# A change to a kernel

A Trainium2 kernel in Tile. Each change is traced through the code before it is run; then its result is given, and at the end why.

## The inputs

The reference program's inputs, by name, type and shape:

~~~text
x: float32 [1, 256, 64, 64]
L0_conv_Wq: float32 [256, 256]
L0_conv_Wk: float32 [256, 256]
L0_conv_Wv: float32 [256, 256]
L0_conv_Wout: float32 [256, 768]
L0_conv_bout: float32 [256]
L1_conv_w_in: float32 [256, 256]
L1_conv_b_in: float32 [256]
L1_conv_dw_w: float32 [256, 1, 3, 3]
L1_conv_dw_b: float32 [256]
L1_conv_ln_g: float32 [256]
L1_conv_ln_b: float32 [256]
L1_conv_w_off: float32 [256, 144]
L1_conv_b_off: float32 [144]
L1_conv_w_mask: float32 [256, 72]
L1_conv_b_mask: float32 [72]
L1_conv_w_out: float32 [256, 256]
L1_conv_b_out: float32 [256]
L1_conv_bn_g: float32 [256]
L1_conv_bn_b: float32 [256]
L1_conv_bn_mean: float32 [256]
L1_conv_bn_var: float32 [256]
L2_attn_wq_w: float32 [256, 256]
L2_attn_wq_b: float32 [256]
L2_attn_wk_w: float32 [256, 256]
L2_attn_wk_b: float32 [256]
L2_attn_wv_w: float32 [256, 256]
L2_attn_wv_b: float32 [256]
L2_attn_wo_w: float32 [256, 256]
L2_attn_wo_b: float32 [256]
L2_attn_wg_w: float32 [1, 1024]
L2_attn_wg_b: float32 [1]
L2_attn_kv_norm_scale: float32 [1, 8, 1, 32, 32]
L2_attn_qk_norm_scale: float32 [1, 8, 1]
L2_ffn_router_w: float32 [8, 256]
L2_ffn_w1: float32 [8, 256, 256]
L2_ffn_b1: float32 [8, 256]
L2_ffn_w2: float32 [8, 256, 256]
L2_ffn_b2: float32 [8, 256]
L3_attn_Wq: float32 [256, 256]
L3_attn_bq: float32 [256]
L3_attn_Wk: float32 [256, 256]
L3_attn_bk: float32 [256]
L3_attn_Wv: float32 [256, 256]
L3_attn_bv: float32 [256]
L3_ffn_Wg: float32 [256, 8]
L3_ffn_bg: float32 [8]
L3_ffn_W1: float32 [8, 256, 1024]
L3_ffn_b1: float32 [8, 1024]
L3_ffn_W2: float32 [8, 1024, 256]
L3_ffn_b2: float32 [8, 256]
~~~

## The kernel

This version passes the check below. Parts that the changes do not touch are left out, as marked.

~~~python
from contextlib import ExitStack
import numpy as np
import concourse.bass as bass
import concourse.tile as tile
from concourse import mybir
from concourse.ap import dram_disjoint_views
from concourse.masks import make_identity
F32 = mybir.dt.float32
BF16 = mybir.dt.bfloat16
I32 = mybir.dt.int32
AF = mybir.ActivationFunctionType
ALU = mybir.AluOpType
AX = mybir.AxisListType
PSUM = bass.MemoryType.PSUM
DRAM = bass.MemoryType.DRAM
P = 128
C = 256
HW = 64
N = HW * HW
NT = N // P
NB = 512
NBLK = N // NB
TPB = NB // P
NH = 8
D = C // NH
NE = 8
# ... lines 27 to 43 left out
CX = C + 4
# ... lines 45 to 70 left out
class Net:
    def __init__(self, tc, A):
        self.tc, self.nc, self.A = tc, tc.nc, A
        self.w = {}
        self.r = {}
    def constants(self, pool):
        nc = self.nc
        self.ident = pool.tile([P, P], F32, tag="ident", name="ident")
# ... lines 79 to 107 left out
        for name, at in PR.items():
            if lo <= at.start and at.stop <= hi:
                self.r[name] = pr[:, at.start - lo : at.stop - lo]
    def par(self, name, i=0, n=1):
        at = PP[name].start + i
        return self.pp[:, at : at + n]
# ... lines 114 to 162 left out
    def norm_parts(self, pool, x, out, eps, on_act):
# ... lines 164 to 166 left out
        room = lambda nm, *more: pool.tile([P, TPB] + list(more), F32, tag=nm, name=nm)[:, :n]
# ... lines 168 to 247 left out
            at = tmp.tile([P, 10 * TR], F32, tag="at", name="m_at", bufs=2)[:, : n * w].rearrange("p (n w) -> p n w", n=n)
# ... lines 249 to 286 left out
        for to, of in ((0, 0), (6, 4)):
            nc.gpsimd.tensor_copy(M[16][:, :, to : to + 2], bc(M[32][:, 1, of : of + 2], 1, 3))
        return M
    def layer0(self, xc, x, xd, done):
        nc, tc = self.nc, self.tc
        mom = self.mom
        with tc.tile_pool(name="l0", bufs=1) as pool, tc.tile_pool(name="l0d", bufs=1, space=DRAM) as dpool:
# ... lines 294 to 306 left out
            ):
# ... lines 308 to 311 left out
                with tc.tile_pool(name="l0m", bufs=1) as tmp, tc.manual_schedule(engines={ET.DVE, ET.Pool, ET.Activation}):
# ... lines 313 to 316 left out
                    T = tpool.tile([P, HW + 1, HW + 1], F32, tag="T", name="l0_T")
# ... lines 318 to 369 left out
    def channels0(self, hf, y, dst, nb, base, ps, also=None):
# ... lines 371 to 378 left out
    def prep0(self, hf, y, q, k, v, vd, recd, T, sums, pool, wp, ps, rest, lead):
# ... lines 380 to 383 left out
        add = lambda o, a: nc.vector.tensor_tensor(o, o, a, ALU.add)
# ... lines 385 to 401 left out
        def keys(nb):
            kt4 = wp.tile([P, TPB, P], F32, tag="kt", name="l0_kt")
            ss = wp.tile([P, TPB, 4], F32, tag="ss", name="l0_ss")
            sq = wp.tile([P, TPB, 4, D], F32, tag="sq", name="l0_sq", bufs=1)
            cols = slice(hf * 2 * P, (hf + 1) * 2 * P)
            ps_v = []
            for i in range(0, TPB, 2):
# ... lines 409 to 415 left out
                nc.scalar.activation(sq[:, i : i + 2], ps_v[-1], AF.Square)
            nc.vector.tensor_reduce(ss, sq, AX.X, ALU.add)
# ... lines 418 to 420 left out
        def values(nb, kt4, ss, ps_v):
            ts = slice(nb * TPB, (nb + 1) * TPB)
            vb = wp.tile([P, TPB, P], F32, tag="vb", name="l0_vb") if v is None else v[:, ts, :]
            nc.vector.reciprocal(ss, ss)
            for i, p in zip(range(0, TPB, 2), ps_v):
                vs = vb[:, i : i + 2, :].rearrange("p t (h c) -> p t h c", c=D)
                nc.vector.tensor_mul(vs, p, bc(ss[:, i : i + 2], 3, D))
            nc.sync.dma_start(out=vd[ts].rearrange("t p c -> p t c"), in_=vb)
            return kt4, vb
# ... lines 430 to 465 left out
        for nb in range(NBLK):
# ... lines 467 to 472 left out
            vals = values(nb, *got)
# ... lines 474 to 485 left out
    def sums0(self, pool, fard, neard):
        nc = self.nc
        plus = lambda o, a, b: nc.vector.tensor_tensor(o, a, b, ALU.add)
        def of(hf):
            S = pool.tile([P, NBLK, NU, D], F32, tag="S", name="l0_S")
# ... lines 491 to 520 left out
    def half0(self, hf, q, k, v, vt, fard, neard, od, recd, M, bd, x, xd, st, vpool, wp, ps, go, more, done):
# ... lines 522 to 560 left out
        for I in range(NBLK):
            rows_of = lambda part, got={}, I=I: lambda accs: self.out_rows(hf, I, accs, got.get("o"), rcp[I], x, xd, st, wp, ps, part)
# ... lines 563 to 619 left out
    def region0(self, full, jobs, wp, ps, after, before=None):
# ... lines 621 to 624 left out
        heads = [(pair, j, slice((2 * pair + j) * D, (2 * pair + j + 1) * D)) for j in range(2) for pair in range(2)]
        def first(i):
# ... lines 627 to 629 left out
            for z, (key, _, qs, m) in enumerate(pieces):
                at = sum(p[3] for p in pieces[:z])
                for pair, j, hp in heads:
# ... lines 633 to 656 left out
        def second(i, sms):
            pieces, _, subs = jobs[i]
            if i == 0:
                if before is not None:
                    before()
                for nm, (wide, fs) in full.items():
                    accs[nm] = ps.tile([P, NB], F32, tag="ab" if nm in "ab" else "cx", name=f"l0_{nm}_ps")
                    for n, (b, qs, at) in enumerate(fs):
                        for _, _, hp in heads:
                            nc.tensor.matmul(accs[nm][hp, at * wide : (at + 1) * wide], b[:, hp], qs, start=(n == 0), stop=False)
            for nm, wide, z, t, at, step, of, skip in subs:
# ... lines 668 to 675 left out
                for lo, hi in runs:
                    for pair, j, hp in heads:
# ... lines 678 to 690 left out
    def out_rows(self, hf, I, accs, o64, rcp, x, xd, st, wp, ps, part):
        nc, w = self.nc, self.w
        if part == 0:
# ... lines 694 to 701 left out
        if part == 0:
# ... lines 703 to 710 left out
        def project(m):
            def go():
                p = ps.tile([P, NB], F32, tag="cx", name="l0_x_ps")
                self.mm(p, [(w["w_out0"][:, wi * 2 + hf, m * P : (m + 1) * P], o[:, wi, :]) for wi in range(3)])
                pv = p.rearrange("p (u r c) -> p u r c", u=NU, r=TR)
                xv = xs[:, m, :].rearrange("p (r u c) -> p u r c", r=TR, u=NU)
                nc.vector.tensor_add(xv, xv, pv)
                if hf == 1:
                    nc.vector.bn_stats(st[m][:, I, :], xs[:, m, :])
                if m == 1:
                    nc.sync.dma_start(out=xd.rearrange("m p n -> p m n")[:, :, cols], in_=xs)
            return go
        self.later += [lambda: None, project(0), project(1)]
    def bn(self, pool):
        nc = self.nc
        bn_s = self.rstd(pool, self.par("bn_var", 0, 2), 1e-5, "bn_s")
        nc.vector.tensor_mul(bn_s, bn_s, self.par("bn_g", 0, 2))
        bn_t = pool.tile([P, 2], F32, tag="bn_t", name="bn_t")
        nc.vector.tensor_sub(bn_t, self.par("b_out", 0, 2), self.par("bn_mean", 0, 2))
        nc.vector.tensor_mul(bn_t, bn_t, bn_s)
        nc.vector.tensor_add(bn_t, bn_t, self.par("bn_b", 0, 2))
        return bn_s, bn_t
    def layer1(self, t, xd):
        nc, tc = self.nc, self.tc
        with tc.tile_pool(name="l1", bufs=1) as pool:
# ... lines 736 to 740 left out
            with tc.tile_pool(name="l1g", bufs=3) as gpool:
                mean, r = self.group_scale(gpool, self.mom)
                nc.vector.tensor_sub(mean, mean, self.par("bout0", 0, 2))
# ... lines 744 to 763 left out
    def layer1_near(self, y, t, xd, pool, dpool, wp, ps):
# ... lines 765 to 769 left out
        for at in (0, VW - 2):
# ... lines 771 to 773 left out
        def values(b):
            vs = wp.tile([P, TPB, C], F32, tag="vs", name="l1_v", bufs=2)
            for i in range(0, TPB, 2):
                p = ps.tile([P, 2, C], F32, tag="acc", name="l1_v_ps", bufs=2)
                for j in range(2):
                    r = b * TPB + i + j
                    for kt in range(2):
                        for h in range(2):
                            nc.tensor.matmul(p[h * HW : (h + 1) * HW, j, :], y[:, kt, h, r + 1, 1 : HW + 1],
                                             w["w_in1"][:, kt, :], start=(kt == 0), stop=(kt == 1))
                nc.vector.tensor_add(vs[:, i : i + 2, :], p, bc(self.row("b_in"), 1, 2))
            for h in range(2):
                r0 = HH * h + b * TPB + 2
                nc.sync.dma_start(out=vt[2 : HW + 2, r0 : r0 + TPB, :], in_=vs[h * HW : (h + 1) * HW])
# ... lines 788 to 798 left out
        with self.tc.manual_schedule(engines={mybir.EngineType.PE}):
            om, wg = {}, {}
            om[0], todo = offsets(0)
            for b in range(NBLK):
                values(b)
# ... lines 804 to 834 left out
        nc.vector.tensor_reduce(low, spare, AX.X, ALU.min)
        nc.vector.tensor_single_scalar(self.flags[:, 0:1], low, 0.0, ALU.is_lt)
    def near_offsets(self, b, y, wp, ps):
# ... lines 838 to 843 left out
        def tap(m, tap):
# ... lines 845 to 849 left out
            if tap == 0:
                nc.scalar.activation(s, src, AF.Identity, bias=self.par("dw_b", m), scale=self.par("dw_w", m * PT))
            else:
                nc.scalar.activation(s, src, AF.Identity, scale=self.par("dw_w", m * PT + tap))
            for r in range(R):
                nc.tensor.matmul(f[r // 2][:, r % 2, m * P : (m + 1) * P], s[:, r], self.ident, is_transpose=True,
# ... lines 856 to 867 left out
        def turn(i):
            fT.append(wp.tile([P, 2, 2, P], F32, tag="fT", name="fT"))
            p = ps.tile([P, 2, 2, P], F32, tag="c", name="l1_c_ps")
            for j in range(2):
                for kt in range(2):
                    nc.tensor.transpose(p[:, kt, j, :], n[i][:, j, kt * P : (kt + 1) * P], self.ident)
            for kt in range(2):
                nc.scalar.activation(fT[i][:, kt], p[:, kt], AF.Gelu, bias=self.par("ln_b", kt), scale=self.par("ln_g", kt))
        def project(i):
            p = ps.tile([P, 2, 3 * GP], F32, tag="m", name="om_ps")
            for j in range(2):
                self.mm(p[:, j, :], [(fT[i][:, kt, j, :], w["w_om1p"][:, kt, :]) for kt in range(2)])
            nc.vector.tensor_add(om[:, 2 * i : 2 * i + 2, :], p, bc(self.row("b_omp"), 1, 2))
        call = lambda g, *a: lambda: g(*a)
        todo = [(k // 2, call(tap, k // PT, k % PT)) for k in range(2 * PT)]
        return om, todo + [(9, norm), (15, call(turn, 0)), (16, call(turn, 1)), (18, call(project, 0)), (19, call(project, 1))]
    def near_weights(self, b, om, spare, wp):
# ... lines 885 to 895 left out
        def powers():
            nc.vector.tensor_reduce(mx, ev, AX.X, ALU.max)
            nc.gpsimd.tensor_tensor(e, e, bc(mx, 2, PT), ALU.subtract)
            nc.scalar.activation(e, e, AF.Exp)
        def hats():
# ... lines 901 to 904 left out
            nc.scalar.activation(hat[:, 1], hat[:, 1], AF.Identity, scale=-1.0, bias=self.one[:, 0:1])
            nc.vector.tensor_reduce(spare[:, b : b + 1], hat[:, 1].rearrange("p r q -> p (r q)"), AX.X, ALU.min)
        def shares():
            nc.vector.tensor_reduce(mx, ev, AX.X, ALU.add)
            nc.vector.reciprocal(mx, mx)
            nc.gpsimd.tensor_tensor(e, e, bc(mx, 2, PT), ALU.mult)
        def across():
            nc.gpsimd.tensor_tensor(ax, hx, bc(om[:, :, 2 * GP :], 2, 3), ALU.mult)
        def columns(kx):
# ... lines 914 to 918 left out
            if kx:
                part = tx[:, :, kx : kx + 2].rearrange("p r d e q -> p r (d e q)")
                nc.gpsimd.tensor_tensor(part, part, tmp.rearrange("p r d e q -> p r (d e q)"), ALU.add)
# ... lines 922 to 931 left out
        todo = [(0, powers), (1, hats), (2, shares), (4, across)] + [(6 + 2 * kx, call(columns, kx)) for kx in range(3)]
        return wg, todo + [(11 + dy, call(rows, dy)) for dy in range(5)]
    def near_products(self, b, xd, t, wg, vks, chunk, bn_s, bn_t, wp, ps):
# ... lines 935 to 937 left out
        held = {}
        def start(i):
            if i == 0:
                for m in range(2):
                    nc.scalar.dma_start(out=sx[:, m], in_=xd[m].rearrange("p (h r x) -> p h r x", h=2, x=HW)[:, :, b * R : (b + 1) * R])
                    nc.scalar.activation(sx[:, m], sx[:, m], AF.Identity, bias=self.par("bout0", m))
            if 2 * b + i + 3 < 2 * NBLK + 2:
                chunk(2 * b + i + 3)
            held["w"] = ps.tile([P, 2, 5, 5, NH], F32, tag="w", name="l1_w_ps")
            nc.scalar.copy(held["w"].rearrange("p r a b g -> p (r a b g)"), wg[:, 2 * i : 2 * i + 2].rearrange("p r a b g -> p (r a b g)"))
            held["acc"] = ps.tile([P, 2, 2, P], F32, tag="acc", name="l1_acc_ps", bufs=2)
        def unit(r, dy):
# ... lines 950 to 952 left out
            acc, at = held["acc"], r + dy
            vk = vks[2 * b + at // 2][:, :, at % 2, :].rearrange("p d (g c) -> p d g c", c=D)
            if dy == 0:
                vk4 = vks[2 * b + (r + 4) // 2][:, :, r % 2, :].rearrange("p d (g c) -> p d g c", c=D)
                held["pr4"] = wp.tile([P, 5, NH, D], F32, tag="pr4", name="l1_pr4", bufs=1)
                nc.gpsimd.tensor_tensor(held["pr4"], vk4, bc(wg[:, r, 4], 3, D), ALU.mult)
            if dy == 4:
                pr = held["pr4"]
            else:
                pr = wp.tile([P, 5, NH, D], F32, tag="pr", name="l1_pr", bufs=3)
                nc.vector.tensor_tensor(pr, vk, bc(held["w"][:, j, dy], 3, D), ALU.mult)
            pf = pr.rearrange("p d g c -> p d (g c)")
            for dx in range(5):
                for m in range(2):
                    nc.tensor.matmul(acc[:, m, j, :], pf[:, dx, m * P : (m + 1) * P], self.ident, is_transpose=True,
# ... lines 968 to 973 left out
            return [None] + [(lambda m: lambda: project(i, aT, m))(m) for m in range(2)]
        def project(i, aT, m):
            o = ps.tile([P, 2, 2, HW], F32, tag="o", name="l1_o_ps")
            self.mm(o.rearrange("p j h x -> p (j h x)"), [(w["w_out1"][:, kt, m * P : (m + 1) * P], aT[:, kt, :]) for kt in range(2)])
            sl = wp.tile([P, 2, 2, HW], F32, tag="sl", name="sl")
            nc.scalar.activation(sl, o, AF.Silu, bias=bn_t[:, m : m + 1], scale=bn_s[:, m : m + 1])
            xs = sx[:, m, :, 2 * i : 2 * i + 2].rearrange("p h r x -> p r h x")
            nc.vector.tensor_add(xs, xs, sl)
        def tokens(h):
            p = ps.tile([P, 2, 2, P], F32, tag="c", name="l1_t_ps")
            for i in range(2):
                for m in range(2):
                    nc.tensor.transpose(p[:, i, m, :], sx[:, m, h, 2 * i : 2 * i + 2], self.ident)
# ... lines 987 to 1015 left out
                        ps = ps_t.tile([P, 2, C], F32, tag="ps", name="pt_ps")
# ... lines 1017 to 1033 left out
    def deform(self, xc, ypad, table, pool):
# ... lines 1035 to 1037 left out
        for m in range(2):
            for tap in range(PT):
                nc.gpsimd.tensor_scalar(diag[:, m, tap, :], self.ident, self.par("dw_w", m * PT + tap), None, ALU.mult)
        base_i = pool.tile([P, 2, T4, NH, PT], I32, tag="base_i", name="base_i")
        for a in range(2):
            part = base_i[a * HW : (a + 1) * HW]
            for i in range(T4):
                nc.gpsimd.iota(part[:, 0, i], pattern=[[0, NH], [1, 3], [0, 3]], base=0, channel_multiplier=1)
                nc.gpsimd.iota(part[:, 1, i], pattern=[[0, NH], [0, 3], [1, 3]], base=2 * i + a, channel_multiplier=0)
# ... lines 1047 to 1057 left out
        ):
            for b in range(NBLK):
                fc = wp.tile([P, 2, NB], F32, tag="fc", name="fc")
                for m in range(2):
# ... lines 1062 to 1064 left out
                    nc.scalar.activation(fc[:, m, :], f_ps.rearrange("p a b -> p (a b)"), AF.Identity, bias=self.par("dw_b", m))
# ... lines 1066 to 1093 left out
                at = wp.tile([P, T4, GP], F32, tag="at", name="at")
# ... lines 1095 to 1099 left out
                nc.vector.tensor_reduce(mx, e, AX.X, ALU.max)
# ... lines 1101 to 1103 left out
                nc.vector.tensor_reduce(mx, sm, AX.X, ALU.add)
# ... lines 1105 to 1116 left out
                for i in range(T4):
                    for g in range(0, NH, 2):
# ... lines 1119 to 1127 left out
                        nc.vector.tensor_reduce(acc[:, i, g * D : (g + 2) * D].rearrange("p (g c) -> p g c", c=D),
                                                sv.rearrange("p (g r) c -> p g c r", g=2), AX.X, ALU.add)
                aT = wp.tile([P, 2, NB], F32, tag="fT", name="aT")
                self.to_channels(ps, "tr", acc, aT)
                for m in range(2):
# ... lines 1133 to 1135 left out
                    nc.scalar.activation(sl, o_ps, AF.Silu, bias=bn_t[:, m : m + 1], scale=bn_s[:, m : m + 1])
                    xs = xc[:, m, b * NB : (b + 1) * NB]
                    nc.vector.tensor_add(xs, xs, sl)
    def to_tokens(self, ps_pool, tag, src, dst):
        nc = self.nc
        for i in range(dst.shape[1]):
            ps = ps_pool.tile([P, C], F32, tag=tag, name="tok_ps")
            for m in range(2):
                nc.tensor.transpose(ps[:, m * P : (m + 1) * P], src[:, m, i * P : (i + 1) * P], self.ident)
# ... lines 1145 to 1158 left out
    def attn2(self, t, S):
        nc, tc = self.nc, self.tc
        with tc.tile_pool(name="a2", bufs=1) as pool:
            A = {}
            A["qk"] = pool.tile([P, NT, 2 * C], F32, tag="qk", name="a2_qk")
            A["v"] = pool.tile([P, NT, C], F32, tag="v", name="a2_v")
            A["vT"] = pool.tile([P, 2, N], F32, tag="vT", name="a2_vT")
            for nm in ("sim", "gate", "fac"):
                A[nm] = pool.tile([P, 2, NT // 2, NH], F32, tag=nm, name=f"a2_{nm}")
            tri = self.triangle(pool)
            wg_bd = pool.tile([P, 2, P], F32, tag="wg_bd", name="wg_bd")
            self.kv_blocks(pool, None, wg_bd)
            ked = pool.tile([P, 2, D], F32, tag="ked", name="a2_ked")
            nc.sync.dma_start(out=ked, in_=self.A["kvn_ed"].rearrange("(m p d) -> p m d", p=P, d=D))
# ... lines 1173 to 1185 stand in the diff
            with (
                left,
                tc.tile_pool(name="a2x", bufs=2) as wp,
                tc.tile_pool(name="a2x_ps", bufs=1, space=PSUM) as ps,
            ):
                bank = lambda few=False: ps.tile([P, TPB * NE if few else NB], F32, tag="few" if few else "r", name="f_r_ps")
                def route(t0, T):
                    n = A["qk"][:, t0 : t0 + T, :].rearrange("p t c -> p (t c)")[:, : T * CX]
                    nT = A["v"][:, t0 : t0 + T, :].rearrange("p t c -> p (t c)").rearrange("p (a n) -> p a n", a=2)
# ... lines 1195 to 1202 left out
    def kv_blocks(self, pool, kv_bd, wg_bd):
        nc, A = self.nc, self.A
# ... lines 1205 to 1209 left out
        nc.gpsimd.memset(wg_bd, 0.0)
        if kv_bd is not None:
            nc.gpsimd.memset(kv_bd, 0.0)
        for h in range(4):
            hp = slice(h * D, (h + 1) * D)
            if kv_bd is not None:
                nc.vector.tensor_copy(kv_bd[hp, :, hp], kvd[hp])
            nc.vector.tensor_mul(wg_bd[hp, :, hp], kvd[hp], bc(wg[hp], 1, 2))
    def triangle(self, pool):
        nc = self.nc
        tri = pool.tile([P, P], F32, tag="tri", name="tri", bufs=1)
        nc.gpsimd.memset(tri, 1.0)
# ... lines 1222 to 1228 stand in the diff
        by_tile = lambda x: x.rearrange("p (s a) h -> p s a h", a=2)
        tiles = lambda b: slice(b * TPB, (b + 1) * TPB)
        of = lambda nm, b: A[nm].rearrange("p a s h -> p s a h")[:, 2 * b : 2 * b + 2]
        q, k, v = (lambda b: A["qk"][:, tiles(b), 0:C]), (lambda b: A["qk"][:, tiles(b), C:]), (lambda b: A["v"][:, tiles(b), :])
        vT = lambda b: A["vT"][:, :, b * NB : (b + 1) * NB]
        room = lambda nm: wp.tile([P, TPB, C], F32, tag=nm, name="a2_" + nm, bufs=1)
        few = ps.tile([P, 2, 4, TPB, NH], F32, tag="few", name="a2_few", bufs=1)
        qk_bias = wp.tile([P, 2 * C], F32, tag="qk_bias", name="a2_qk_bias", bufs=1)
        nc.scalar.dma_start(out=qk_bias, in_=self.A["pr"][PR["b_qkv2"].start :][: 2 * C].partition_broadcast(P))
        held = {}
        def of_block(b):
            if b not in held:
                rows = []
                held[b] = {"rows": rows, "few": few[:, b % 2]}
                held[b].update(zip(("stats", "root", "scales", "apply"), self.norm_parts(wp, t[:, tiles(b), :], rows, 1e-5, True)))
            return held[b]
        def turn(b):
            h = held[b]
            h["nT"] = wp.tile([P, 2, NB], F32, tag="nT", name="a2_nT", bufs=2)
            for m in range(2):
                p = ps.tile([P, NB], F32, tag="a", name="tr_ps")
                for i in range(TPB):
                    nc.tensor.transpose(p[:, i * P : (i + 1) * P], h["rows"][i][:, m * P : (m + 1) * P], self.ident)
# ... lines 1252 to 1275 stand in the diff
                self.mm(p, [(held[b]["nT"][:, kt, i * P : (i + 1) * P], w["w_qkv2"][:, kt, : 2 * C]) for kt in range(2)])
                nc.vector.tensor_add(A["qk"][:, b * TPB + i, :], p, qk_bias)
        def squares(b):
            held[b]["ksq"] = room("u")
            nc.scalar.activation(held[b]["ksq"], k(b), AF.Square)
        def across(b, half):
            h = held[b]
            if half == 0:
# ... lines 1284 to 1289 stand in the diff
            nc.vector.tensor_scalar_max(h["few"][:, 0:2], h["few"][:, 0:2], 1e-24)
            h["kl"] = wp.tile([P, TPB, NH], F32, tag="kl", name="a2_kl", bufs=2)
            nc.scalar.activation(h["few"][:, 0], h["few"][:, 0], AF.Sqrt)
            nc.scalar.activation(h["kl"], h["few"][:, 1], AF.Sqrt)
        def sims(b):
            h = held[b]
            nc.vector.tensor_reduce(h["few"][:, 2], heads(h["dot"]), AX.X, ALU.add)
            nc.vector.tensor_tensor(of("sim", b), by_tile(h["few"][:, 2]), bc(bc(self.row("qk_scale"), 1, 2), 1, 2), ALU.mult)
        def inverse(b):
            h = held[b]
            h["r"] = wp.tile([P, TPB, NH], F32, tag="r", name="a2_r", bufs=2)
            nc.vector.tensor_mul(h["few"][:, 0], h["few"][:, 0], h["kl"])
            nc.vector.reciprocal(h["r"], h["few"][:, 0])
        def mixes(b):
            h = held[b]
            h["u"] = room("u")
            for i in range(0, TPB, 2):
                p = ps.tile([P, 2, 2, P], F32, tag="u", name="a2_u_ps")
                for j in range(2):
                    for m in range(2):
                        self.mm(p[:, j, m, :], [(vT(b)[:, m, (i + j) * P : (i + j + 1) * P], wg_bd[:, m, :])])
                nc.vector.tensor_mul(h["u"][:, i : i + 2, :], p.rearrange("p t m c -> p t (m c)"), k(b)[:, i : i + 2, :])
        def mixed(b):
            nc.vector.tensor_reduce(held[b]["few"][:, 3], heads(held[b]["u"]), AX.X, ALU.add)
        def gates(b):
            h = held[b]
            g, r = h["few"][:, 3], h["r"]
            nc.vector.tensor_mul(g, g, r)
            up = wp.tile([P, TPB, NH], F32, tag="up", name="a2_up", bufs=2)
            nc.vector.tensor_scalar(up, g, self.row("wg_b"), 0.0, ALU.add, ALU.max)
            nc.vector.scalar_tensor_tensor(g, g, self.row("wg_b"), up, ALU.add, ALU.mult)
            nc.vector.tensor_scalar_add(of("gate", b), by_tile(g), 1e-5)
            gr = wp.tile([P, TPB, NH], F32, tag="gr", name="a2_gr", bufs=2)
            nc.vector.scalar_tensor_tensor(gr, g, 1e-5, r, ALU.add, ALU.mult)
            nc.gpsimd.tensor_tensor(heads(k(b)), heads(k(b)), bc(gr, 3, D), ALU.mult)
        def bias(b):
            nc.gpsimd.tensor_tensor(t[:, tiles(b), :], t[:, tiles(b), :], bc(self.row("wo_b"), 1, TPB), ALU.add)
        def norm(b):
            n = room("n")
            held[b]["rows"] += [n[:, i, :] for i in range(TPB)]
            held[b]["scales"]()
            held[b]["apply"]()
        with self.tc.manual_schedule(engines={ET.PE, ET.DVE, ET.Activation, ET.Pool}):
            for b in range(2):
                of_block(b)["stats"](range(TPB))
                held[b]["root"]()
            norm(0)
# ... lines 1337 to 1350 stand in the diff
                across(b, 1)
# ... lines 1352 to 1378 stand in the diff
        def product(ti):
            if ti % 8 == 0:
                banks.append(ps.tile([P, 8, 2, D], F32, tag=f"st{ti // 8}", name="a2_st_ps"))
            for m in range(2):
                for h in range(4):
                    hp, at = slice(h * D, (h + 1) * D), slice(m * P + h * D, m * P + (h + 1) * D)
                    nc.tensor.matmul(banks[-1][hp, ti % 8, m, :], A["v"][:, ti, at], A["qk"][:, ti, C + at.start : C + at.stop], start=True, stop=True)
            if ti % 4 == 3 or ti == NT - 2:
                lo = ti // 4 * 4
# ... lines 1388 to 1391 left out
    def attn2_fac(self, A):
# ... lines 1393 to 1399 left out
        ):
# ... lines 1401 to 1408 left out
            nc.vector.tensor_reduce(seg, self.ident.rearrange("p (s h) -> p s h", h=NH), AX.X, ALU.add)
            nc.vector.tensor_reduce(hot, self.ident.rearrange("p (s h) -> p h s", h=NH), AX.X, ALU.add)
            nc.gpsimd.tensor_copy(hotT.rearrange("p (s h) -> p s h", h=NH), bc(self.ident[:NH, :NH], 1, NS))
            rows = ps.tile([P, 2, 2, P], F32, tag="rows", name="a2_rows")
            for j, nm in enumerate(("gate", "sim")):
                for a in range(2):
                    nc.tensor.transpose(rows[:, j, a, :], A[nm][:, a].rearrange("p s h -> p (s h)"), self.ident)
# ... lines 1416 to 1418 left out
            def carry(ends, scan, first, fill, wait=lambda: None):
# ... lines 1420 to 1437 left out
                nc.vector.tensor_reduce(out, z, AX.X, ALU.add)
                return out
            ends = pool.tile([P, 4], F32, tag="ends", name="a2_ends")
            nc.vector.tensor_reduce(ends[:, 0:1], g, AX.X, ALU.add)
            nc.vector.tensor_reduce(ends[:, 1:2], s, AX.X, ALU.max)
# ... lines 1443 to 1451 left out
            nc.scalar.activation(far, mx[:, 1:], AF.Exp, scale=-1.0, bias=c2[:, 1:2])
# ... lines 1453 to 1474 left out
            for a in range(2):
                nc.tensor.transpose(p[:, a, :], s[:, a * P : (a + 1) * P], self.ident)
            nc.vector.tensor_copy(A["fac"].rearrange("p a s h -> p a (s h)"), p)
    def attn2_sum(self, t, A, tri, ked, wp, ps, route):
# ... lines 1479 to 1482 left out
        room = lambda i: w["w_qkv2"].rearrange("p k n -> p (k n)")[:, i * NB : (i + 1) * NB].rearrange("p (m j n) -> p m j n", m=2, j=2)
# ... lines 1484 to 1488 left out
        def turn(u):
            p = ps.tile([P, 2, 2, P], F32, tag="r", name="a2_qT_ps")
            for m in range(2):
                for j in range(2):
                    nc.tensor.transpose(p[:, m, j, :], A["qk"][:, 2 * u + j, m * P : (m + 1) * P], self.ident)
            qTs[u] = room(u % 2)
            nc.scalar.copy(qTs[u], p)
# ... lines 1496 to 1508 left out
        def context(u):
# ... lines 1510 to 1529 left out
            cTs[u] = room(2)
# ... lines 1531 to 1543 left out
        with self.tc.manual_schedule(engines={ET.PE, ET.DVE, ET.Activation, ET.Pool}):
            scale(0)
            turn(0)
            scale(1)
            scores(0)
            for u in range(U + 6):
                if u + 2 < U:
                    scale(u + 2)
                if u + 1 < U:
                    turn(u + 1)
# ... lines 1554 to 1565 left out
                do(u, 1, "turn", 0)
                do(u, 2, "turn", 1, True)
# ... lines 1568 to 1602 left out
    def attn2_chunks(self, t, ctxt, sim, gate):
        nc, tc, w, A = self.nc, self.tc, self.w, self.A
        with (
            tc.tile_pool(name="a2c", bufs=1) as pool,
            tc.tile_pool(name="a2w", bufs=2) as wp,
            tc.tile_pool(name="a2_ps", bufs=2, space=PSUM) as ps,
            tc.tile_pool(name="a2_psz", bufs=2, space=PSUM) as ps_z,
        ):
# ... lines 1611 to 1613 left out
            wg_bd = pool.tile([P, 2, P], F32, tag="wg_bd", name="wg_bd")
            self.kv_blocks(pool, kv_bd, wg_bd)
# ... lines 1616 to 1618 left out
            for b in range(NBLK):
# ... lines 1620 to 1632 left out
                heads = lambda x: x.rearrange("p t (h d) -> p t h d", d=D)
                nc.gpsimd.tensor_tensor(tmp[:, :, 0:C], q, k, ALU.mult)
                nc.vector.tensor_reduce(sim[:, tiles, :], heads(tmp[:, :, 0:C]), AX.X, ALU.add)
                nc.vector.tensor_mul(sim[:, tiles, :], sim[:, tiles, :], bc(self.row("qk_scale"), 1, TPB))
                kv = qkv[:, :, C:]
                sq = wp.tile([P, TPB, 2 * C], F32, tag="tmp", name="a2_sq", bufs=1)
                nc.scalar.activation(sq, kv, AF.Square)
                ss = wp.tile([P, TPB, 2 * NH], F32, tag="ss", name="a2_ss")
                nc.vector.tensor_reduce(ss, heads(sq), AX.X, ALU.add)
# ... lines 1642 to 1644 left out
                nc.vector.tensor_mul(heads(kv), heads(kv), bc(ss, 3, D))
# ... lines 1646 to 1650 left out
                for i in range(TPB):
                    p = ps.tile([P, 2, P], F32, tag="a", name="a2_u_ps")
                    for m in range(2):
                        self.mm(p[:, m, :], [(vT[:, m, i * P : (i + 1) * P], wg_bd[:, m, :])])
                    nc.vector.tensor_mul(u[:, i, :], p.rearrange("p m c -> p (m c)"), k[:, i, :])
                g = gate[:, tiles, :]
                nc.vector.tensor_reduce(g, heads(u), AX.X, ALU.add)
# ... lines 1658 to 1661 left out
                nc.vector.tensor_mul(heads(v), heads(v), bc(g, 3, D))
                for i in range(TPB):
                    before = wp.tile([P, 2, P], F32, tag="before", name="a2_before")
# ... lines 1665 to 1675 left out
                    for h in range(NH):
# ... lines 1677 to 1686 left out
                        nc.vector.tensor_reduce(own[:, h, :], z, AX.X, ALU.add)
                    nc.vector.tensor_add(c, c, own.rearrange("p h e -> p (h e)"))
    def attn2_scans(self, sim, gate, fac):
# ... lines 1690 to 1693 left out
        ):
            rows = []
            for nm, src in (("simT", sim), ("gateT", gate)):
                dst = pool.tile([NH, N], F32, tag=nm, name=nm)
                for b in range(NBLK):
                    p = ps.tile([NH, NB], F32, tag="tr", name="a2s_tr")
                    for i in range(TPB):
                        nc.tensor.transpose(p[:, i * P : (i + 1) * P], src[:, b * TPB + i, :], self.ident)
# ... lines 1702 to 1726 left out
            for i in range(NT):
                nc.tensor.transpose(p[:, i, :], s[:, i * P : (i + 1) * P], self.ident[:NH, :NH])
# ... lines 1729 to 1733 left out
        self.before = pool.tile([P, P], F32, tag="before", name="before")
# ... lines 1735 to 1750 left out
    def clear_list(self, k, like, pool):
        zero = self.zero
        self.nc.vector.tensor_single_scalar(zero[:, :1], like[:, :1].bitcast(I32), 0, ALU.bitwise_and)
        part = self.xs[k * N : (k + 1) * N, :].rearrange("(p a) c -> p a c", p=P)
        self.nc.sync.dma_start(out=part, in_=bc(zero.bitcast(F32), 1, N // P))
    def top2(self, pool, lg, hot, w, e1):
        nc = self.nc
        T = lg.shape[1]
        it = self.count[:, :NE]
        ms = []
        for r in range(2):
            m = pool.tile([P, TPB], F32, tag=f"f_m{r}", name=f"top_m{r}")[:, :T]
            nc.vector.tensor_reduce(m, lg, AX.X, ALU.max)
# ... lines 1764 to 1767 left out
            nc.vector.tensor_reduce(first, key, AX.X, ALU.min)
# ... lines 1769 to 1783 left out
    def route(self, t0, T, t, S, wp, n, nT, bank):
        part = self.route_parts(t0, T, t, S, wp, n, nT, bank)
        for stage in (
            (("stats", range(T)), ("root",), ("scales",), ("norm",)), (("turn", 0),), (("turn", 1), ("move", range(T))),
            (("logits",), ("top",), ("exp",), ("weigh",), ("count",)), (("place",), ("find",), ("scatter", range(T))),
        ):
            for name, *args in stage:
                part[name](*args)
            yield
    def route_parts(self, t0, T, t, S, wp, n, nT, bank):
# ... lines 1794 to 1796 left out
        tiles = slice(t0, t0 + T)
        small = lambda p: p[:, : T * NE].rearrange("p (i e) -> p i e", e=NE)
        flat = lambda a: a.rearrange("p i e -> p (i e)")
        room = lambda nm, *lead: wp.tile([P] + list(lead) + [TPB, NE], F32, tag=nm, name=nm, bufs=1)
# ... lines 1801 to 1810 left out
        def turn(k, on_act=False):
            p = bank()
            for i in range(T):
                nc.tensor.transpose(p[:, i * P : (i + 1) * P], n[:, i, k * P : (k + 1) * P], self.ident)
            (nc.scalar.copy if on_act or k == 0 else nc.vector.tensor_copy)(nT[:, k, :], p[:, : T * P])
        def move(which):
            if L == 2:
                for i in which:
                    nc.scalar.activation(t[:, t0 + i, :], t[:, t0 + i, :], AF.Identity, bias=got["shift"][:, i : i + 1], scale=got["more"][:, i : i + 1])
        def logits():
# ... lines 1821 to 1823 left out
            lg = got["lg"] = room("f_lg")[:, :T]
# ... lines 1825 to 1828 left out
        def top():
            hot = got["hot"] = room("f_hot", 2)[:, :, :T]
            got["exp"], got["weigh"] = self.top2(wp, got["lg"], hot, n[:, :, C + 1 : C + 3].rearrange("p i r -> p r i"), n[:, :, C + 3])
        def count():
            hot = got["hot"]
            both = got["both"] = room("f_both")[:, :T]
# ... lines 1835 to 1846 left out
        def find():
            at = room("f_at")[:, :T]
            nc.vector.tensor_add(at, got["pos"], bc(self.base, 1, T))
            sl = room("f_sl", 2)[:, :, :T]
            nc.vector.tensor_tensor(sl, got["hot"], bc(at, 1, 2), ALU.mult)
            place = wp.tile([P, 2, TPB], F32, tag="f_place", name="f_place", bufs=1)[:, :, :T]
            nc.vector.tensor_reduce(place, sl, AX.X, ALU.add)
# ... lines 1854 to 1861 left out
        return {"stats": stats, "root": root, "scales": scales, "norm": norm, "turn": turn, "move": move, "logits": logits, "top": top,
                "exp": lambda: got["exp"](), "weigh": lambda: got["weigh"](), "count": count, "place": place, "find": find, "scatter": scatter}
    def tile_table(self, S, wp, bank):
# ... lines 1865 to 1876 left out
        last = tl([1], "last")
        nc.vector.tensor_scalar_add(last, ends[:, NE - 1 : NE], -1.0)
        tau = tl([NTILE], "tau")
        nc.vector.tensor_scalar(tau, self.count, last, None, ALU.min)
# ... lines 1881 to 1883 left out
        nc.vector.tensor_reduce(ex, past, AX.X, ALU.add)
# ... lines 1885 to 1888 left out
        nc.vector.tensor_reduce(skip, past, AX.X, ALU.add)
# ... lines 1890 to 1898 left out
        nc.vector.tensor_reduce(skip, past, AX.X, ALU.add)
        nc.vector.tensor_sub(skip, skip, tau)
        nc.vector.tensor_scalar(tau, self.count, last, None, ALU.is_le)
# ... lines 1902 to 1904 left out
        for i in range(0, NTILE, 4):
            n = min(4, NTILE - i)
            part = S["off"][:, i : i + n, :].rearrange("p i k -> p (i k)")
            nc.vector.scalar_tensor_tensor(part, self.nth[:, : n * NI], float(2 * N), part, ALU.add, ALU.mult)
# ... lines 1909 to 1921 left out
    def expert_tiles(self, S, tiles, wp, ps):
        nc, A = self.nc, self.A
# ... lines 1924 to 1944 left out
        def turn(x):
            p = ps.tile([P, 2, MT], F32, tag="x", name="f_x_ps", bufs=2)
            for k in range(2):
                for i in range(NI):
                    nc.tensor.transpose(p[:, k, i * P : (i + 1) * P], x[:, i, k * P : (k + 1) * P], self.ident)
            xT = wp.tile([P, 2, MT], F32, tag="xT", name="f_xT")
            nc.vector.tensor_copy(xT, p)
            return xT
        def first(xT, w1):
            h = wp.tile([P, KH, MT], F32, tag="h", name="f_h")
            for m in range(KH):
# ... lines 1956 to 1959 left out
                nc.scalar.activation(h[:, m, :], q, AF.Gelu, bias=w1[:, 2 * hidden + m : 2 * hidden + m + 1])
# ... lines 1961 to 2025 left out
        tiles = list(tiles)
        nc.scalar.activation(wp.tile([P, 1], F32, tag="g", name="f_gelu", bufs=1), self.one, AF.Gelu)
        ld = {i: load(i) for i in tiles[:ahead]}
        xT = turn(ld[tiles[0]][0])
        to = where(tiles[0], ld[tiles[0]][0])
        done = None
        for i in tiles:
# ... lines 2033 to 2037 left out
            if i < tiles[-1]:
                xT = turn(ld[i + 1][0])
# ... lines 2040 to 2049 left out
    def combine(self, b, t, pool):
        nc = self.nc
        y = self.outputs(b, pool.tile([P, 2, TPB, C], F32, tag="g", name="f_g"))
        part = t[:, b * TPB : (b + 1) * TPB, :]
        for r in range(2):
            nc.vector.tensor_tensor(part, part, y[:, r], ALU.add)
# ... lines 2056 to 2061 left out
    def moe(self, t, L):
        tc = self.tc
        with tc.tile_pool(name=f"f{L}", bufs=1) as pool:
            S = self.moe_state(pool, L)
# ... lines 2066 to 2068 left out
            ):
                bank = lambda few=False: ps.tile([P, NB], F32, tag="r", name="f_r_ps")
# ... lines 2071 to 2080 left out
    def attn3(self, t, S):
# ... lines 2082 to 2087 left out
        ):
# ... lines 2089 to 2097 left out
            with tc.tile_pool(name="a3m_ps", bufs=1, space=PSUM) as ps:
# ... lines 2099 to 2101 left out
                for m in range(2):
# ... lines 2103 to 2106 left out
                    self.mm(p, [(wT[:, kt, C + m * P : C + (m + 1) * P], self.par("bq3", kt)) for kt in range(2)])
# ... lines 2108 to 2111 left out
            ):
# ... lines 2113 to 2115 left out
                def bank(few=False):
                    banks.append(banks.pop(0))
                    return ps.tile([P, NB], F32, tag=banks[-1], name="a3_q_ps")
                room = lambda: wp.tile([P, TPB * CX + 2 * NB], F32, tag="room", name="f_room")
                norms = {}
                def add(b):
                    y = room()[:, : 2 * TPB * C].rearrange("p (r i c) -> p r i c", r=2, c=C)
                    self.outputs(b, y)
                    part = t[:, b * TPB : (b + 1) * TPB, :]
                    for r in range(2):
                        nc.vector.tensor_tensor(part, part, y[:, r], ALU.add)
# ... lines 2127 to 2136 left out
                def norm(b):
# ... lines 2138 to 2141 left out
                    for i in range(TPB):
                        nc.scalar.activation(places(b, i), t[:, b * TPB + i, :], AF.Identity, bias=shift[:, i : i + 1], scale=r[:, i : i + 1])
                places = lambda b, i: vs[:, 2 * b + i // 2, 2 * (i % 2) : 2 * (i % 2) + 2, :].rearrange("p s c -> p (s c)")
                def turn(b, k):
                    if k == 0:
                        kss[b] = wp.tile([P, 2, 8, P], F32, tag="ks", name="a3_ks", bufs=1)
                    p = bank()
                    for i in range(TPB):
                        nc.tensor.matmul(p[:, i * P : (i + 1) * P], places(b, i)[:, k * P : (k + 1) * P], self.ident, is_transpose=True,
                                         start=(i == 0), stop=(i == TPB - 1))
                    nc.scalar.copy(kss[b][:, :, 2 * k : 2 * k + 2, :], p.rearrange("p (r s n) -> p r s n", r=2, s=2))
# ... lines 2153 to 2238 left out
                def values(g):
                    b, j = divmod(g, NPAIR)
                    if j == 0:
                        acc[b] = [ps.tile([P, 2, QB], F32, tag=f"o{z}", name=f"a3_o{z}_ps") for z in "abcd"]
                    ra, rb, rc, rd = acc[b]
                    e, et = es.pop(g)
                    for out, i, right, side in (
                        (ra[:, 0], 2, e[:, 0], 0), (ra[:, 1], 3, et[:, 2], 1), (rd[:, 0], 0, e[:, 3], 2), (rb[:, 0], 4, et[:, 0], 0),
                        (rb[:, 1], 5, et[:, 1], 1), (rc[:, 0], 6, e[:, 2], 0), (rc[:, 1], 1, et[:, 3], 1),
                    ):
                        nc.tensor.matmul(out, vs[:, j, i, :], right, start=(j == 0 and side != 1), stop=(j == NPAIR - 1 and side != 0))
                    if j == NPAIR - 1:
                        oT = oTs[b] = wp.tile([P, 2, 2, QB], F32, tag="oT", name="a3_oT", bufs=1)
                        flat = oT.rearrange("p m h n -> p (m h) n")
                        u1, u2 = small("u1"), small("u2")
                        nc.scalar.copy(u1, ra[:, 0])
                        nc.vector.tensor_tensor(u2, u1, ra[:, 1], ALU.add)
                        together(u1, u2, rd[:, 0], rb, rc, flat[:, 0], flat[:, 1:3], flat[:, 3])
# ... lines 2257 to 2409 left out
    def run(self, x, out):
        tc, nc = self.tc, self.nc
        with tc.tile_pool(name="const", bufs=1) as cpool, ExitStack() as left:
# ... lines 2413 to 2428 left out
            with tc.tile_pool(name="tok", bufs=1) as tpool:
# ... lines 2430 to 2434 left out
                with tc.tile_pool(name="moe", bufs=1, side="right") as mpool:
                    S = self.moe_state(mpool)
# ... lines 2437 to 2494 left out
    at = np.arange(2 * GP).reshape(NH, PT, 2).transpose(2, 1, 0).reshape(-1)
# ... lines 2496 to 2547 left out
    A = {}
    feed = {}
    for name, a in arrays.items():
        A[name] = nc.dram_tensor(f"in_{name}", a.shape, mybir.dt.from_np(a.dtype), kind="ExternalInput").ap()
# ... lines 2552 to 2557 left out
~~~

## The check

Each version is built for the chip and then run in the instruction-level simulator with its race detector on. The run must end, and the outputs must be finite and agree with the reference within bounds. A version can fail by a data race, a semaphore race, a deadlock, NaN or inf, wrong values, a read of memory that it has not written, or a refusal by the build. The simulator fills memory that was never written with NaN and refuses most reads of bytes that still belong to an earlier tile. Tile gives a tile its slot at its first write; tiles of one tag take their slots in the order in which the code first writes them, while other ready work may be reordered; a deadlock over slots is found when the kernel is built. The race detector takes semaphore waits and drains, with what follows from them, as order. Queue order serves between TensorE's matmuls and transposes, except in the row-tile case below; on another engine it does not order a compute instruction's write after an earlier compute instruction's read, whatever the distance. It also counts as data races, when nothing orders them, two engines on one PSUM bank and 32-partition quadrant, reads included; two matmuls from different row tiles of one tiling mode into one bank and quadrant; and two Pool instructions in which different Q7 cores both read or both write the same 16 partitions, the cores being counted from each operand's start partition. A wait on an engine's compute instruction covers its earlier compute instructions. Most reads of SBUF or PSUM bytes last written under another tensor's name are refused, padding included.

## Change 1, to the kernel above

~~~diff
--- before.py
+++ after.py
@@ -1173,13 +1173,11 @@
             dif = pool.tile([P, 2, D], F32, tag="dif", name="a2_dif")
             nc.vector.tensor_tensor(dif, ked, bc(ked[:, :, 0], 2, D), ALU.not_equal)
             nc.vector.tensor_reduce(self.flags[:, 1:2], dif.rearrange("p m d -> p (m d)"), AX.X, ALU.max)
-            part = pool.tile([P, 4], F32, tag="part", name="a2_part")
-            nc.vector.tensor_reduce(part, self.ident.rearrange("p (h d) -> p h d", d=D), AX.X, ALU.add)
             with (
                 tc.tile_pool(name="a2w", bufs=2) as wp,
                 tc.tile_pool(name="a2_ps", bufs=2, space=PSUM) as ps,
             ):
-                self.attn2_project(t, A, wg_bd, part, wp, ps)
+                self.attn2_project(t, A, wg_bd, wp, ps)
             left = ExitStack()
             A["st"] = left.enter_context(tc.tile_pool(name="a2s", bufs=1)).tile([P, NT, 2, D], F32, tag="st", name="a2_st")
             self.attn2_fac(A)
@@ -1222,7 +1220,7 @@
         nc.gpsimd.affine_select(out=tri, in_=tri, pattern=[[1, P]], base=0, channel_multiplier=-1,
                                 compare_op=ALU.is_ge, fill=0.0)
         return tri
-    def attn2_project(self, t, A, wg_bd, part, wp, ps):
+    def attn2_project(self, t, A, wg_bd, wp, ps):
         nc, w = self.nc, self.w
         ET = mybir.EngineType
         heads = lambda x: x.rearrange("p t (h d) -> p t h d", d=D)
@@ -1252,24 +1250,19 @@
                 nc.scalar.copy(h["nT"][:, m, :], p)
         def values(b):
             h = held[b]
-            h["sq"] = wp.tile([P, 2, NB], F32, tag="sq", name="a2_sq", bufs=1)
             for m in range(2):
                 p = ps.tile([P, NB], F32, tag="a", name="a2_v_ps")
                 self.mm(p, [(w["w_qkv2"][:, kt, 2 * C + m * P : 2 * C + (m + 1) * P], h["nT"][:, kt, :]) for kt in range(2)])
                 nc.scalar.activation(vT(b)[:, m, :], p, AF.Identity, bias=self.par("bv2", m))
-                nc.scalar.activation(h["sq"][:, m, :], p, AF.Square, bias=self.par("bv2", m))
-        def value_lengths(b):
-            h = held[b]
-            for i in range(TPB):
-                for m in range(2):
-                    nc.tensor.matmul(h["few"][:, 0, i, 4 * m : 4 * m + 4], h["sq"][:, m, i * P : (i + 1) * P], part, start=True, stop=True)
         def value_rows(b):
+            held[b]["vsq"] = room("sq")
             for i in range(0, TPB, 2):
                 p = ps.tile([P, 2, C], F32, tag="a", name="a2_vb_ps")
                 for j in range(2):
                     for m in range(2):
                         nc.tensor.transpose(p[:, j, m * P : (m + 1) * P], vT(b)[:, m, (i + j) * P : (i + j + 1) * P], self.ident)
                 nc.scalar.copy(v(b)[:, i : i + 2, :], p)
+                nc.scalar.activation(held[b]["vsq"][:, i : i + 2, :], p, AF.Square)
         def project(b, which):
             for i in which:
                 p = ps.tile([P, 2 * C], F32, tag="b", name="a2_qkv_ps", bufs=3)
@@ -1284,6 +1277,8 @@
                 h["dot"] = room("dot")
             at = slice(2 * half, 2 * half + 2)
             nc.gpsimd.tensor_tensor(h["dot"][:, at], q(b)[:, at], k(b)[:, at], ALU.mult)
+        def value_lengths(b):
+            nc.vector.tensor_reduce(held[b]["few"][:, 0], heads(held[b]["vsq"]), AX.X, ALU.add)
         def lengths(b):
             h = held[b]
             nc.vector.tensor_reduce(h["few"][:, 1], heads(h["ksq"]), AX.X, ALU.add)
@@ -1337,14 +1332,12 @@
             turn(0)
             values(0)
             norm(1)
-            for b in range(NBLK):
-                last = b == NBLK - 1
+            for b in range(NBLK - 1):
                 project(b, (0, 1))
                 across(b, 0)
                 if b > 0:
                     mixes(b - 1)
-                if b + 1 < NBLK:
-                    turn(b + 1)
+                turn(b + 1)
                 if b + 2 < NBLK:
                     of_block(b + 2)["stats"](range(2))
                 project(b, (2, 3))
@@ -1352,27 +1345,39 @@
                 if b > 0:
                     mixed(b - 1)
                 squares(b)
-                value_lengths(b)
                 if b > 0:
                     inverse(b - 1)
                     gates(b - 1)
                 value_rows(b)
-                if b + 1 < NBLK:
-                    values(b + 1)
+                values(b + 1)
                 if b + 2 < NBLK:
                     held[b + 2]["stats"](range(2, TPB))
                     held[b + 2]["root"]()
+                value_lengths(b)
                 lengths(b)
-                if last:
-                    mixes(b)
                 if b + 2 < NBLK:
                     norm(b + 2)
                 sims(b)
                 bias(b)
-                if last:
-                    mixed(b)
-                    inverse(b)
-                    gates(b)
+            b = NBLK - 1
+            value_rows(b)
+            project(b, (0, 1))
+            across(b, 0)
+            mixes(b - 1)
+            mixed(b - 1)
+            inverse(b - 1)
+            gates(b - 1)
+            value_lengths(b)
+            project(b, (2, 3))
+            across(b, 1)
+            squares(b)
+            mixes(b)
+            mixed(b)
+            lengths(b)
+            sims(b)
+            inverse(b)
+            gates(b)
+            bias(b)
     def attn2_states(self, A, ps):
         nc = self.nc
         st, banks = A["st"], []
~~~

### Trace

1. The hunks, in order.
 - attn2: the `part` tile and its reduce over `self.ident` go. The call loses an argument.
 - Signature of `attn2_project`: `part` goes.
 - `values`: tile `sq` [P, 2, NB] and its Square go. Old `value_lengths` (TensorE matmuls into `few[:, 0]`) goes.
 - `value_rows`: new `vsq = room("sq")`, [P, TPB, C], bufs=1, with a ScalarE Square from PSUM `p`.
 - New `value_lengths`: VectorE reduce of `vsq` into plane 0 of `few`.
 - Main loop: runs b = 0..6. `value_lengths` moves after `value_rows`. The last block, b = 7, is written out with a new order: `value_rows`, `project`, `across`, mixes/mixed/inverse/gates of 6, `value_lengths`, `project`, `across`, `squares`, `mixes`, `mixed`, `lengths`, `sims`, `inverse`, `gates`, `bias`. Tags touched include "sq", "u", "dot", "a", "b", "few".

2. Is `part` still used anywhere? The definition, the argument and the one matmul that read it all leave together. No other printed line in `attn2_project` names it, so nothing dangles.

3. Does the new square compute the same quantity? `vT(b)` is written with `AF.Identity, bias=self.par("bv2", m)`, so the bias is already inside. `p` holds its transposes, and Square of `p` is the squared biased value in token rows. The old form squared `p` plus the bias in channel rows and summed 32 channels per head by matmul. `heads` with d=32 gives [P, 4, 8, 32], and reducing X gives [P, 4, 8], which is the shape of `few[:, 0]`. The value matches.

4. Operands. ScalarE may read PSUM and write SBUF, and VectorE may write fp32 to PSUM, as the Trainium skill's PSUM page allows. `vsq` is 4 x 256 x 4 = 4096 bytes per partition. The old `sq` was 2 x 512 x 4 = 4096 bytes, under the same tag. PSUM tags stay at a: 2, b: 3, u: 2 and few: 1, eight banks.

5. Tag "sq", one slot. `value_rows(0)` writes it in two pieces (i = 0, 2), covering all four rows, and `value_lengths(0)` reads it later in the same trip. Trip 1 writes only after that read in code order. For the end, `value_lengths(6)` sits in trip 6, before `value_rows(7)`. The write-read-write sequence never crosses.

6. Tag "dot", one slot. `across(6, 0)` and `across(6, 1)` write and `sims(6)` reads at the end of trip 6. `across(7, 0)` takes the slot after that, and `sims(7)` reads after `across(7, 1)`. The order is sound.

7. Is plane 0 of `few` written before the clamp reads it? In a loop trip, `value_lengths(b)` precedes `lengths(b)`, which holds `tensor_scalar_max(h["few"][:, 0:2], ...)`. In the last block `value_lengths(7)` also comes first. Block 7 uses `few[:, 1]` and block 6 `few[:, 0]`, so `inverse(6)` and `gates(6)` meet their own planes. Block 5, the earlier user of half 1, was finished by `gates(5)` in trip 6. ScalarE and VectorE share this bank, but Tile serializes same-bank pairs of engines.

8. Tag "u", one slot, with two users: `held[b]["ksq"] = room("u")` in `squares`, and `h["u"] = room("u")` in `mixes`; `room` has bufs=1. First trip, b = 0: `squares(0)` writes `ksq`, and `lengths(0)` reads it by `tensor_reduce(h["few"][:, 1], heads(h["ksq"]), ...)`. Trip 1: `mixes(0)` takes the slot, `mixed(0)` reads, `squares(1)` takes it, `lengths(1)` reads. A middle trip, b = 4, repeats this: mixes(3), mixed(3), squares(4), lengths(4). Each tile's last reader precedes the next tile's first writer.

9. Same tag in the written-out last block. After trip 6, `lengths(6)` has read `ksq` of 6. Then `mixes(6)` writes u, `mixed(6)` reads it, and `squares(7)` writes `ksq` of 7 into the slot. The next lines are `mixes(b)`, `mixed(b)`, `lengths(b)`. So `mixes(7)` makes a new tile of tag "u" whose first write is the VectorE `tensor_mul(h["u"][:, i : i + 2, :], ...)`. The only slot belongs to `ksq` of 7, whose remaining reader is the VectorE reduce in `lengths(7)`, further on. Two tiles must live in one slot.

10. Could the scheduler run the `lengths(7)` reduce first? The block stands inside `manual_schedule(engines={ET.PE, ET.DVE, ET.Activation, ET.Pool})`, so VectorE keeps the written order. The multiply waits for the release of `ksq`; that release depends on all its accessors, the reduce among them; the reduce is queued behind the multiply and behind `mixed(7)`, on the same engine. That is a cycle. The old text had `lengths(b)` ahead of `if last: mixes(b)`, which avoided it.

11. Would the reduce read overwritten bytes instead? That would need the slot to be handed over with an access still pending. Release waits for every accessor, so the handover does not happen and the wait stands.

12. Remaining places. `project(7, ...)` reads `nT` of 7, made by `turn(7)` in trip 6. `values(7)` also ran in trip 6, ahead of `value_rows(7)`. `bias(7)` last touches only `t`. `gates(7)` scales `k(7)` after `squares(7)`, `mixes(7)` and both `across(7)` halves have it in their operands. These hold.

13. Weighing. The arithmetic, shapes and the "sq" and "few" uses close. The one fault is certain under the fixed VectorE order: `mixes(7)` needs the "u" slot that `ksq` of 7 keeps until `lengths(7)`. The forecast is a slot deadlock, found when the kernel is built. The remaining doubt is whether manual scheduling lets that reduce move ahead.

Verdict before the run: it deadlocks (chance of passing: 4 in 100).

### Result

The version deadlocked.

~~~text
DeadlockException: Deadlock detected!
Tile a2_u_17234 (needed by I-17240, InstTensorTensor from kernel.py::1306) is waiting for a slot of tag 'u' of pool 'a2w' (bufs=1); all of that tag's slots are held by a2_u_17232.
If the tiles on a line above must be live at the same time, raise bufs= for their tag or give some of them another tag.
  line 2559, in kernel: with tile.TileContext(nc) as tc:
~~~

## Trying a fix

Steps 9 and 10 found it. `a2_u_17232`, holding the one slot of tag 'u' in pool 'a2w', is block 7's `ksq`; `a2_u_17234`, needed by I-17240 at line 1306, is the tile of `mixes(7)`. The repair must put `lengths(7)` before that multiply.

~~~diff
--- before.py
+++ after.py
@@ -1372,7 +1372,7 @@
             across(b, 1)
             squares(b)
+            lengths(b)
             mixes(b)
             mixed(b)
-            lengths(b)
             sims(b)
             inverse(b)
~~~

`lengths(7)` now reads `ksq` before the multiply of `mixes(7)` takes the slot, and its inputs are ready: `value_lengths(7)` and `squares(7)` stand above it. `inverse(7)` still follows both `lengths(7)` and `mixed(7)`. No tile or slot is added, so space is unchanged. The loop keeps the safe order already. What remains is a fault that the build deadlock hid, such as one in the new `vsq` path or in left-out lines; the printed uses of tags "sq", "dot" and "few" show none. Chance of passing: 93 in 100.

The patched version passed the check.

The run confirms that moving `lengths(b)` ahead of `mixes(b)` removes the cycle and that no second fault stood behind it; the patched version was not run on a chip. The patch cures the fault and gives up the change's placing of block 7's mixes before its lengths. "The repair must put `lengths(7)` before that multiply" is too strong: another tag for the last `ksq`, made in `squares`, would also take it out of that slot.

## Why change 1 failed

The deciding rule is that a slot stays held until its tile's last access, so where a tag has one slot (bufs=1) and the last reader and the next tile's first write are on one engine whose order is kept, as here, the reader has to be written first. It comes from the message and the code. In the passing kernel `lengths(b)` stood before `if last: mixes(b)`, so the slot was free.

On a chip. The build stops while the instructions are being ordered, so no program exists and nothing reaches a chip.

The trace in hindsight. Steps 8 to 10 decided it, and they hold. The result settles the doubt left in step 13, whether the reduce could move ahead of the multiply: the build found no order. Step 10 takes VectorE's written order from the `manual_schedule` name and its engine list; the message agrees with it, and so does the pass of the patched version, in which only the written order of these calls changed.

To carry over. When a loop's last trip is peeled and its calls reordered, list for each tag every tile that uses it, and check that no tile's last access has to wait, through an engine's kept order or through data, for the first write of the tile that is to take its slot. With bufs=1 that is the next tile of the tag.
